# A change to a kernel

A Trainium2 kernel in raw Bass. Each change is traced through the code before it is run; then its result is given, and at the end why.

## The inputs

From the reference program:

~~~python
kernel_name = 'mk_gnn_resnorm_d4_gnn_r32_1c2ccd'
~~~

The reference program's inputs, by name, type and shape:

~~~text
x: float32 [50000, 64]
src: int32 [50000]
dst: int32 [50000]
edge_type_8: int32 [50000]
edge_weight1: float32 [50000, 1]
L1_gnn_W: float32 [8, 64, 64]
L2_gnn_eW1: float32 [129, 128]
L2_gnn_eb1: float32 [128]
L2_gnn_eW2: float32 [128, 128]
L2_gnn_eb2: float32 [128]
L2_gnn_nW1: float32 [192, 128]
L2_gnn_nb1: float32 [128]
L2_gnn_nW2: float32 [128, 64]
L2_gnn_nb2: float32 [64]
L3_gnn_W1: float32 [64, 64]
L3_gnn_b1: float32 [64]
L3_gnn_W2: float32 [64, 64]
L3_gnn_b2: float32 [64]
L3_gnn_W_emb: float32 [64, 64]
L3_gnn_b_emb: float32 [64]
~~~

## The kernel

This version passes the check below. Parts that the changes do not touch are left out, as marked.

~~~python
import itertools
import numpy as np
import concourse.bass as bass
from concourse import mybir
from contextlib import ExitStack
F32 = mybir.dt.float32
F16 = mybir.dt.float16
BF16 = mybir.dt.bfloat16
I32 = mybir.dt.int32
U16 = mybir.dt.uint16
ALU = mybir.AluOpType
ACT = mybir.ActivationFunctionType
AX = mybir.AxisListType
P = 128
N = 50000
D = 64
HID = 128
REL = 8
QUAD = 4
QUADS = 98
ROUNDS = QUADS // 2
QE = QUAD * P
FULLQ = N // QE
RESTQ = N - FULLQ * QE
T = QUADS * QUAD
NR = P * T
PADKEY = NR - 1
CH = 28
CHUNKS = T // CH
CROUNDS = CHUNKS // 2
CW = CH * D
# ... lines 32 to 40 left out
BL = 8
BH = 49
BANKS = 49
RING = 4
SLOTS = 8
UNIT = 28
# ... lines 47 to 50 left out
HELD = 128
# ... lines 52 to 55 left out
XR = 8
# ... lines 57 to 62 left out
WHELD = 64
# ... lines 64 to 74 left out
def rounds(eng, count, body, alone=1):
# ... lines 76 to 82 left out
def prepare(nc, K, src, dst, rel, ew, x, xp):
    with ExitStack() as ctx:
        def sb(name, shape, dt=F32):
            return ctx.enter_context(nc.sbuf_tensor(f"pre_{name}", shape, dt))
        sems = []
        def sem(name):
            sems.append(ctx.enter_context(nc.semaphore(f"pre_{name}")))
            return sems[-1]
        lists = (("src", src, PADKEY), ("dst", dst, PADKEY), ("rel", rel, 0), ("ew", ew, 0))
        raw = [sb(f"raw_{n}", [QUADS, QE], F32 if n == "ew" else I32) for n, _, _ in lists]
# ... lines 93 to 143 left out
        def _(dve):
# ... lines 145 to 157 left out
            nc.vector.tensor_copy(K["iota16"][:, :], iotai[:, 0:T])
# ... lines 159 to 168 left out
            for n, name in enumerate(("src", "dst", "rel", "ew")):
# ... lines 170 to 172 left out
                if n < 2:
                    high, low = K["high_" + name], K["low_" + name]
# ... lines 175 to 178 left out
                    nc.vector.tensor_copy(high[:, :, :], highi[:, :, :]).then_inc(s_v, 1)
# ... lines 180 to 209 left out
def flat(ap):
    return ap[:, :, :].rearrange("p j q -> p (j q)")
class Sorter:
    def __init__(self, nc, K, label, order, name, payload, listing):
        self.nc, self.K, self.label, self.order = nc, K, label, order
        self.listing, self.payload = listing, payload
        self.low, self.high = flat(K["low_" + name]), flat(K["high_" + name])
        self.s = {}
    def sem(self, name):
        if name not in self.s:
            self.s[name] = self.K["semaphore"](f"order_{name}")
        return self.s[name]
# ... lines 222 to 234 left out
        self.prior = sb("prior", [BH, T, BL], I32)
# ... lines 236 to 252 left out
        self.within = sb("within", [1, STEPS], I32)
# ... lines 254 to 256 left out
        self.p_k, self.p_ht, self.p_v = p_k, p_ht, p_v
        self.place = sb("place", [P, T, 4], I32)
        self.target = sb("target", [P, T], I32)
        self.rank = sb("rank", [P, T])
# ... lines 261 to 268 left out
    def step(self, dve, op):
        self.n += 1
        op.then_inc(self.sem("pre"), 1)
        dve.wait_ge(self.sem("pre"), self.n)
    def dve_digits(self, dve):
# ... lines 274 to 276 left out
        nc.vector.tensor_copy(self.low16[:, :], self.low).then_inc(self.sem("pre"), 1)
# ... lines 278 to 305 left out
    def counted(self, c, copy):
        return copy(self.counts[:, c * PARTT:(c + 1) * PARTT, :],
                    self.p_h[c % len(self.p_h)][0:BH, 0:PARTT * BL].rearrange("p (t l) -> p t l", l=BL))
    def act_counts(self, act, c):
        act.wait_ge(self.sem("ph"), c + 1)
        self.counted(c, self.nc.scalar.copy).then_inc(self.sem("counts"), 1)
    def dve_counts(self, dve, c):
        dve.wait_ge(self.sem("ph"), c + 1)
        self.counted(c, self.nc.vector.tensor_copy).then_inc(self.sem("counts"), 1)
    def dve_prefix(self, dve):
        nc, K = self.nc, self.K
# ... lines 317 to 322 left out
        self.nc.tensor.matmul(self.p_s[0:BH, 0:1], self.K["after"][0:BH, 0:BH], self.row[:, :],
                              start=True, stop=True).then_inc(self.sem("base"), 1)
    def dve_starts(self, dve):
        nc, K = self.nc, self.K
# ... lines 327 to 331 left out
        nc.vector.tensor_copy(self.prior[:, 0, :], self.starts[:, :]).then_inc(self.sem("pre"), 1)
# ... lines 333 to 338 left out
    def dve_split(self, dve):
# ... lines 340 to 343 left out
        nc.vector.tensor_copy(prior16[:, :, 1, :], self.upper).then_inc(self.sem("prior"), 1)
    def dve_passed(self, dve):
        nc, K = self.nc, self.K
        self.step(dve, nc.vector.tensor_scalar(self.endi[:, :], self.ends[:, :], -1.0, 0.0, ALU.add, ALU.max))
        self.step(dve, nc.vector.tensor_scalar(self.tilei[:, :], self.endi[:, :], 7, None, ALU.logical_shift_right))
        self.step(dve, nc.vector.tensor_tensor(self.lastb[:, :], self.tilei[:, :], K["bucket"][0:BH, :], ALU.add))
        self.step(dve, nc.vector.tensor_copy(self.endi[:, :], self.lastb[:, :]))
        nc.vector.tensor_scalar(self.groupi[:, 0:1], self.endi[:, BL - 1:BL], 4, None, ALU.logical_shift_right
                                ).then_inc(self.sem("pre"), 1)
        self.n += 1
        self.step(dve, nc.vector.tensor_scalar(self.groupi[:, 1:3], self.endi[:, BL // 2 - 1:BL:BL // 2], 3, None,
                                               ALU.logical_shift_right))
        nc.vector.tensor_scalar(self.group[:, :], self.groupi[:, :], 1.0, None, ALU.add).then_inc(self.sem("group"), 1)
        for l in range(BL):
            op = nc.vector.tensor_scalar(self.begun[:, l, :], K["batch"][0:BH, :], self.ends[:, l:l + 1], None,
                                         ALU.is_ge)
        op.then_inc(self.sem("group"), 1)
        for l in range(BL):
            nc.vector.tensor_scalar(self.passed[:, l, :], K["iota"][0:BH, :], self.lastb[:, l:l + 1], None,
                                    ALU.is_gt).then_inc(self.sem("passed"), 1)
    def pe_steps(self, pe):
        nc, K = self.nc, self.K
# ... lines 366 to 379 left out
    def dve_table(self, dve):
        nc, K, order = self.nc, self.K, self.order
# ... lines 382 to 394 left out
            self.step(dve, nc.vector.tensor_copy(order["keys"][:, part], self.p_j[half][:, 0:T]))
# ... lines 396 to 403 left out
        if "halves" in order:
# ... lines 405 to 412 left out
            halves = order["halves"][0:1, :, :]
            half_i = self.steps_i[:, :].rearrange("p (g k) -> p g k", k=HS)
            half_c = self.clipped[:, :].rearrange("p (g k) -> p g k", k=HS)
            nc.vector.tensor_scalar(halves[:, :, 0:1], half_i[:, :, HS - 1:HS], 1.0, None, ALU.add)
            self.step(dve, nc.vector.tensor_scalar(self.clipped[:, :], self.clipped[:, :], 2, None,
                                                   ALU.logical_shift_right))
            nc.vector.tensor_scalar(halves[:, :, 1:2], half_c[:, :, HS - 1:HS], 1.0, None, ALU.add
# ... lines 420 to 422 left out
        self.step(dve, nc.vector.tensor_scalar(self.clipped[:, :], self.clipped[:, :], 1 if "halves" in order else 3,
# ... lines 424 to 429 left out
        self.step(dve, nc.vector.tensor_copy(order["table"][:, :], self.steps_i[:, :]))
        self.step(dve, nc.vector.tensor_scalar(order["table"][:, :], order["table"][:, :], HELD - 1, None,
# ... lines 432 to 438 stand in the diff
    def dve_payload(self, dve):
        nc, K, place = self.nc, self.K, self.place
        other, third, extra = self.payload
        nc.vector.tensor_copy(place[:, :, 0], flat(K[other])).then_inc(self.sem("place"), 1)
        nc.vector.scalar_tensor_tensor(out=place[:, :, 1], in0=self.low, scalar=float(P), in1=self.high,
                                       op0=ALU.mult, op1=ALU.add).then_inc(self.sem("place"), 1)
        if third == "rel":
            nc.vector.scalar_tensor_tensor(out=place[:, :, 2], in0=flat(K["src"]), scalar=float(REL),
                                           in1=flat(K["rel"]), op0=ALU.mult, op1=ALU.add
                                           ).then_inc(self.sem("place"), 1)
        else:
            nc.vector.tensor_copy(place[:, :, 2], flat(K[third])).then_inc(self.sem("place"), 1)
        if extra is None:
            nc.vector.memset(place[:, :, 3], 0).then_inc(self.sem("place"), 1)
        else:
            nc.vector.tensor_copy(place.bitcast(F32)[:, :, 3], flat(K[extra])).then_inc(self.sem("place"), 1)
    def dve_rank(self, dve, q):
# ... lines 456 to 458 left out
        if q >= 2:
            dve.wait_ge(self.sem("rank"), q - 1)
# ... lines 461 to 466 left out
        op.then_inc(self.sem("rank"), 1)
    def dve_unit(self, dve, u):
# ... lines 469 to 472 left out
        dve.wait_ge(self.sem("rank"), UQ * (u + 1))
# ... lines 474 to 480 left out
        nc.vector.scalar_tensor_tensor(out=self.pos[:, :], in0=self.first[:, :, 0], scalar=256.0,
                                       in1=self.rank[:, part], op0=ALU.mult, op1=ALU.add).then_inc(s_pos, 1)
# ... lines 483 to 493 left out
    def pe_spread(self, pe, q):
        n = len(self.p_k)
        if q >= n:
            pe.wait_ge(self.sem("rank"), q - n + 1)
# ... lines 498 to 508 left out
    def pe_lookup(self, pe, q):
# ... lines 510 to 512 left out
        if u >= len(self.p_v) and q % UQ == 0:
            pe.wait_ge(self.sem("pos"), 8 * (u - len(self.p_v)) + 1)
        for j in range(QUAD):
            t = q * QUAD + j
            at = (t % UNIT) * 2 * BL
# ... lines 518 to 537 left out
def order_sources(nc, K, sort, x, y):
    with ExitStack() as ctx:
        def sb(name, shape, dt=F32):
            return ctx.enter_context(nc.sbuf_tensor(f"s_{name}", shape, dt))
        def ps(name, shape):
            return ctx.enter_context(nc.psum_tensor(f"s_{name}", shape, F32))
        def sem(name):
            return sort.sem(name)
# ... lines 546 to 549 left out
        hot_high = [sb(f"hot_high{h}", [P, QUAD, P], F16) for h in range(2)]
        hot_low = [sb(f"hot_low{h}", [P, QUAD, T], F16) for h in range(2)]
        NX = 4
        LAG = 2
        xc = [sb(f"xc{h}", [P, HC, D]) for h in range(NX)]
# ... lines 555 to 567 stand in the diff
        rows = sb("rows", [9, HID])
        which = sb("which", [9, 3])
        s_bias = sem("bias")
        s_weights = K["semaphore"]("weights")
        s_xp = K["semaphore"]("x_padded")
        sort.p_steps = p_v[0]
        s_hot = sem("hot")
        s_deg = sem("deg")
        s_root = sem("root")
        s_max = sem("max")
        s_degree = sem("degree")
        s_y = sem("y")
        s_xin = [sem(f"xin{h}") for h in range(NX)]
        s_xout = [sem(f"xout{h}") for h in range(NX)]
        s_put = K["slots_dma"]
# ... lines 583 to 589 stand in the diff
        @block.gpsimd
        def _(pool):
            for t in range(T):
# ... lines 593 to 596 left out
        def _(sp):
            sp.wait_ge(s_xp, 16 * (XPARTS + 1))
            for c in range(HCHUNKS + LAG):
                if c < HCHUNKS:
# ... lines 601 to 609 left out
            for h in range(NX):
                sp.wait_ge(s_xout[h], 16 * (HCHUNKS // NX))
        @block.vector
        def _(dve):
# ... lines 614 to 616 left out
            sort.dve_prefix(dve)
            sort.dve_starts(dve)
            sort.dve_split(dve)
# ... lines 620 to 656 stand in the diff
                    if c == 0:
                        dve.wait_ge(s_degree, 3)
                    dve.wait_ge(s_xin[h], 16 * (c // NX + 1))
                    nc.vector.tensor_tensor(xc[h][:, :, :], xc[h][:, :, :],
# ... lines 661 to 670 stand in the diff
            summed, other = K["summed"]
            nc.vector.tensor_tensor(summed[:, :], summed[:, :], other[:, :], ALU.add)
            nc.vector.memset(K["ones3"][:, :], 1.0)
            b = 0
            def step(op):
                nonlocal b
                op.then_inc(s_bias, 1)
                b += 1
                dve.wait_ge(s_bias, b)
# ... lines 680 to 697 left out
            for b3 in range(3):
# ... lines 699 to 701 left out
                if b3 == 0:
                    step(nc.vector.tensor_scalar(rows[:, :], row16[:, :], which[:, 0:1], None, ALU.mult))
                else:
                    step(nc.vector.scalar_tensor_tensor(out=rows[:, :], in0=row16[:, :], scalar=which[:, b3:b3 + 1],
                                                        in1=rows[:, :], op0=ALU.mult, op1=ALU.add))
            step(nc.vector.tensor_copy(to[:, :], rows[:, :]))
        @block.tensor
        def _(pe):
            for c in range(PARTS):
                sort.pe_counts(pe, c)
            sort.pe_base(pe)
# ... lines 713 to 747 stand in the diff
        def ps(name, shape):
            return ctx.enter_context(nc.psum_tensor(f"{label}_{name}", shape, F32))
        sems = []
        def sem(name):
            sems.append(ctx.enter_context(nc.semaphore(f"stair_{name}")))
            return sems[-1]
        msgs = sb("msgs", [P, HELD * D])
        hot = [sb(f"hot{h}", [P, GS, P]) for h in range(2)]
        stage = [sb(f"stage{r}", [P, 512]) for r in range(RING)] if rows is None else None
        blank = sb("blank", [P, 512])
        if wide:
            ring = ps("ring", [P, 2 * RING * 512])
            nodes = K["iota"]
            spare = [ring[:, n * 512:(n + 1) * 512] for n in range(5, 8)]
            s_half = sem("half")
        else:
            ring = ps("ring", [P, RING * 512])
            nodes = ps("nodes", [P, 512])
            spare = [ps(f"spare{n}", [P, 512]) for n in range(3)]
        step = 2 * D if wide else D
        s_land = K["slots_dma"]
        before = K["landed"]()
# ... lines 770 to 779 left out
        if fresh is not None:
# ... lines 781 to 804 left out
            s_keys = sem("keys")
        if rows is not None:
            s_begun = sem("begun")
            if start is not None:
                s_rows = [sem(f"rows{c}") for c in range(ROWPARTS)]
# ... lines 810 to 815 left out
        if turned is not None:
            keyt = sb("keyt", [KS, 7, P], F16)
# ... lines 818 to 827 left out
        if sort is not None:
            sort.digits(sb)
# ... lines 830 to 835 stand in the diff
            y_to = y_out.rearrange("(p t) f -> p (t f)", p=P) if y_out is not None else None
            flat_x = [[msgs[:, (h * len(weights) + n) * 512:(h * len(weights) + n + 1) * 512]
                       for n in range(len(weights))] for h in range(2)]
            p_x = spare[1:1 + len(weights)] if finish is not None else [spare[1]]
            p_x2 = [p_x, [ring[:, 1024:1536], ring[:, 1536:2048]]] if finish is not None else [[spare[1]], [spare[2]]]
            p_o = [ring[:, h * 512:(h + 1) * 512] for h in range(2)]
            s_pflip = sem("pflip")
            s_flat = sem("flat")
# ... lines 844 to 847 left out
        if finish is not None:
            x_in, full = finish
# ... lines 850 to 868 left out
        def bank(m, count=1):
# ... lines 870 to 902 left out
        def _(pool):
            if fresh is not None:
                pool.wait_ge(s_index, 1)
            for i in range(T):
                if i >= HELD and i % SLOTS == 0:
                    pool.wait_ge(s_room, (i - HELD) // SLOTS + 1)
# ... lines 909 to 929 left out
        def _(sp):
            if fresh is not None:
                sp.dma_start(entry[:, :, :].rearrange("p t c -> p (t c)"),
                             fresh.rearrange("(p t) c -> p (t c)", p=P)).then_inc(s_list, 16)
# ... lines 934 to 956 left out
            if conv is not None:
                ends = list(itertools.accumulate(STORED))
                stores = 0
                def store(m, count):
                    sp.wait_ge(s_y, m + count)
                    if finish is None:
                        sp.dma_start(y_to[:, m * 512:(m + count) * 512], bank(m, count)).then_inc(s_yout, 16)
# ... lines 964 to 966 left out
                    sp.dma_start(to_full[0:112, part], bank(m, count)[0:112, :]).then_inc(s_yout, 16)
                    sp.dma_start(to_full[112:LASTP, part], bank(m, count)[112:LASTP, :]).then_inc(s_yout, 16)
                    last = min((m + count) * BL, LASTT) - m * BL
                    if last > 0:
                        sp.dma_start(full[LASTP * T + m * BL:LASTP * T + m * BL + last, :].rearrange(
                            "(a t) f -> a (t f)", a=1), bank(m, count)[LASTP:P, 0:last * D]).then_inc(s_yout, 16)
# ... lines 973 to 983 left out
            if normed is not None:
                for c in range(CHUNKS + 1):
                    if c < CHUNKS:
                        sp.wait_ge(s_norm, c + 1)
                        sp.dma_start(x_out[:, c * CW:(c + 1) * CW], rows[:, c * CW:(c + 1) * CW]).then_inc(s_xout, 16)
# ... lines 989 to 996 left out
        def _(dve):
# ... lines 998 to 1002 left out
            if fresh is not None:
# ... lines 1004 to 1006 left out
                for c in range(QUAD):
                    nc.vector.tensor_scalar(chosen[:, c, :], tiles_of[:, :], K["slots"][0:PART, c:c + 1], None,
                                            ALU.is_equal).then_inc(s_chosen, 1)
# ... lines 1010 to 1014 left out
                for half in range(2):
                    dve.wait_ge(s_pkeys, half + 1)
                    part = slice(half * T, (half + 1) * T)
                    nc.vector.scalar_tensor_tensor(out=order["keys"][:, part], in0=order["keys"][:, part],
                                                   scalar=float(-P), in1=spare[1 + half][:, 0:T],
# ... lines 1020 to 1022 left out
            for g in range(GROUPS):
                if g >= 2:
                    dve.wait_ge(s_group, g - 1)
                nc.vector.tensor_tensor(hot[g % 2][:, :, :], bc(nodes[:, 0:P].unsqueeze(1), [P, GS, P]),
                                        bc(order["keys"][:, g * GS:(g + 1) * GS].unsqueeze(2), [P, GS, P]),
                                        ALU.is_equal).then_inc(s_hot, 1)
                tiles = dve.value_load(order["gates"][0:1, g, 0:1], min_val=1, max_val=T)
                banks = dve.value_load(order["gates"][0:1, g, 1:2], min_val=1, max_val=BANKS)
                dve.wait_ge(s_ready, tiles)
# ... lines 1032 to 1037 stand in the diff
                        nc.vector.tensor_copy(extra16[:, :, a, :], extrat[:, :, :]).then_inc(s_parts, 1)
                        dve.wait_ge(s_parts, 2 * a + 1)
                        if a < 2:
# ... lines 1041 to 1043 left out
                if turned is not None and g == 2:
                    for half, (a, b) in enumerate(((0, 4), (4, 7))):
                        dve.wait_ge(s_pkeyt, half + 1)
                        nc.vector.tensor_copy(keyt[:, a:b, :], spare[1 + half][0:KS, 0:(b - a) * P].rearrange(
                            "p (k e) -> p k e", e=P)).then_inc(s_keyt, 1)
                if sort is not None:
# ... lines 1050 to 1060 left out
                        sort.dve_split(dve)
                    if g == 32:
                        dve.wait_ge(sort.sem("prior"), 1)
# ... lines 1064 to 1069 stand in the diff
                    nc.vector.tensor_reduce(var[m % 2][:, :], of_nodes(sq[m % 2]), AX.X, ALU.add).then_inc(s_var, 1)
                def inverse_of(m):
                    dve.wait_ge(s_std, m + 1)
                    nc.vector.reciprocal(rstd[m % NC][:, :], std[m % 2][:, :]).then_inc(s_rstd, 1)
                for m in range(BANKS):
# ... lines 1075 to 1079 left out
                    if finish is None:
                        nc.vector.scalar_tensor_tensor(out=of_nodes(bank(m)), in0=of_nodes(bank(m)), scalar=0.0,
                                                       in1=bc(K["dinv"][:, m * BL:(m + 1) * BL].unsqueeze(2), [P, BL, D]),
# ... lines 1083 to 1102 left out
            if normed is not None:
                dve.wait_ge(s_group, GROUPS)
                def spread_of(c):
# ... lines 1106 to 1108 left out
                    nc.vector.reciprocal(rstd[c % 2][:, :], std[:, :]).then_inc(s_rstd, 1)
# ... lines 1110 to 1125 left out
        def _(pe):
# ... lines 1127 to 1144 left out
            if wide:
                if fresh is not None:
# ... lines 1147 to 1154 left out
            if extra is not None:
                pe.wait_ge(s_list, 16)
                for c in range(QUAD):
                    mm = flip128(nc, spare[0][0:PART, c * P:(c + 1) * P],
                                 entry.bitcast(F32)[:, c * PART:(c + 1) * PART, 3], K["ident"][:, :])
                mm.then_inc(s_pextra, 1)
# ... lines 1161 to 1167 stand in the diff
                    tile = nc.s_assert_within(
# ... lines 1169 to 1175 stand in the diff
                        moved = bc(moved.unsqueeze(1), [P, 2, D])
# ... lines 1177 to 1182 stand in the diff
                            mm = flip128(nc, spare[1 + half][0:KS, (k - a) * P:(k - a + 1) * P],
                                         order["keys"][:, k * KS:(k + 1) * KS], K["ident"][:, :])
                        mm.then_inc(s_pkeyt, 1)
# ... lines 1186 to 1192 left out
            if conv is not None:
                def flips(m):
                    pe.wait_ge(s_stage, BL * (m + 1))
                    if finish is not None:
# ... lines 1197 to 1199 left out
                    of = (bank(m),) if finish is None else (bank(m), x_held[m % XB][:, :])
# ... lines 1201 to 1221 left out
            if normed is not None:
                if wide:
                    pe.wait_ge(s_stage, BL * BANKS)
                for c in range(CHUNKS):
                    pe.wait_ge(s_norm, c + 1)
                    for n in range(NQ):
# ... lines 1228 to 1230 left out
                        for j in range(2):
                            at = (c * CH + n * QUAD + 2 * j) * D
# ... lines 1233 to 1236 left out
        def _(act):
# ... lines 1238 to 1245 left out
            halves = [0]
            def kept(r, h):
                return ring[:, (2 * r + h) * 512:(2 * r + h + 1) * 512].rearrange("p (t f) -> p t f", f=2 * D)[:, :, 0:D]
            def refill(r, of, s_done):
# ... lines 1250 to 1253 left out
                act.wait_ge(s_half, halves[0])
# ... lines 1255 to 1269 left out
            def bank_out(m):
# ... lines 1271 to 1283 left out
                for k in range(BL):
                    at = (r * BL + k) * step
                    nc.scalar.activation(held[:, k * D:(k + 1) * D], ring[:, at:at + D], ACT.Identity,
                                         scale=scale[:, m * BL + k:m * BL + k + 1]).then_inc(s_stage, 1)
# ... lines 1288 to 1310 left out
            for m in range(BANKS):
# ... lines 1312 to 1318 left out
                if wide and not begins:
# ... lines 1320 to 1324 left out
                if rows is not None:
# ... lines 1326 to 1329 left out
                    load_first(m + 2 * RING)
            if rows is None:
                for r in range(RING):
# ... lines 1333 to 1338 stand in the diff
                    if m == 0:
                        act.wait_ge(s_group, GROUPS)
# ... lines 1341 to 1350 left out
                def root_of(m):
# ... lines 1352 to 1354 left out
                    nc.scalar.activation(std[m % 2][:, :], var[m % 2][:, :], ACT.Sqrt, scale=1.0 / D,
# ... lines 1356 to 1367 left out
            if normed is not None:
# ... lines 1369 to 1376 left out
                def turned_out(c):
                    for n in range(NQ):
# ... lines 1379 to 1382 left out
                        nc.scalar.copy(flat_t[c % 2][:, n * QUAD * D:(n + 1) * QUAD * D],
                                       spare[1 + k % 2][:, 0:QUAD * D]).then_inc(s_turn, 1)
# ... lines 1385 to 1394 left out
def mlp_pass(nc, K, order, region, source, expanded, keyrows, ews, messages, sums, weights):
    with ExitStack() as ctx:
        def sb(name, shape, dt=F32):
            return ctx.enter_context(nc.sbuf_tensor(f"m_{name}", shape, dt))
        def ps(name, shape):
            return ctx.enter_context(nc.psum_tensor(f"m_{name}", shape, F32))
        sems = []
        def sem(name):
            sems.append(ctx.enter_context(nc.semaphore(f"mlp_{name}")))
            return sems[-1]
# ... lines 1405 to 1413 left out
        e1 = [piece(2), piece(3)]
        biased = [piece(4), piece(5)]
        e2 = [piece(6), piece(7)]
        ew = [region.bitcast(BF16)[0:9, 2 * (later + n * QE):2 * (later + n * QE) + QE] for n in range(8, 12)]
# ... lines 1418 to 1426 left out
        before = K["landed"]()
# ... lines 1428 to 1430 left out
        s_ew = [sem(f"ew{r}") for r in range(4)]
# ... lines 1432 to 1437 left out
        s_step = sem("step")
# ... lines 1439 to 1443 left out
        s_e1 = sem("e1")
# ... lines 1445 to 1542 left out
        def _(dve):
            nc.vector.memset(blank[:, :], 0.0).then_inc(s_blank, 1)
            nc.vector.tensor_copy(nodes[:, 0:P], K["iota"][:, 0:P]).then_inc(s_nodes, 1)
            def turned(g):
# ... lines 1547 to 1549 left out
                nc.vector.tensor_scalar(hot[g % HOTS][:, :, :].rearrange("p k e -> p (k e)"), keyrow[g % HOTS][:, :],
                                        K["slots"][:, 0:1], None, ALU.is_equal).then_inc(s_turned, 1)
# ... lines 1552 to 1570 left out
            def one_hots(g):
                if g >= HOTS:
                    dve.wait_ge(s_half, 2 * (g - HOTS) + 2)
                nc.vector.tensor_tensor(hot[g % HOTS][:, :, :], bc(nodes[:, 0:P].unsqueeze(1), [P, GS, P]),
                                        bc(order["keys"][:, g * GS:(g + 1) * GS].unsqueeze(2), [P, GS, P]),
                                        ALU.is_equal).then_inc(s_hot, 1)
# ... lines 1577 to 1581 left out
                    tiles = dve.value_load(order["halves"][0:1, e, 0:1], min_val=1, max_val=T)
# ... lines 1583 to 1589 left out
        def _(pe):
# ... lines 1591 to 1593 left out
            for g in range(GROUPS):
                _, at = nc.values_load_multi_w_load_instructions(
                    order["expand"][0:1, g * GS:(g + 1) * GS], [mybir.EngineType.PE], min_val=0,
                    max_val=((T - 1) * D << 16) + (RING * BL - 1) * D,
# ... lines 1598 to 1610 left out
            def turn(q):
# ... lines 1612 to 1614 left out
                at = q % (2 * XR) * QUAD * P
# ... lines 1616 to 1642 left out
            for g in range(GROUPS):
                _, at = nc.values_load_multi_w_load_instructions(
                    table[:, g * GS:(g + 1) * GS], [mybir.EngineType.PE], min_val=0,
                    max_val=((RING * QUAD - 1) * HID << 16) + (WHELD - 1) * HID,
# ... lines 1647 to 1663 left out
        def _(act):
# ... lines 1665 to 1682 left out
            def first(q):
# ... lines 1684 to 1686 left out
                nc.scalar.activation(e1[q % 2], p_1[:, :], ACT.Silu, bias=weights["b1"][:, 0:1]).then_inc(s_e1, 1)
# ... lines 1688 to 1717 left out
def place_and_relate(nc, K, sort, x, agg, x1, xw, wall):
    with ExitStack() as ctx:
        def sb(name, shape, dt=F32):
            return ctx.enter_context(nc.sbuf_tensor(f"d_{name}", shape, dt))
        def ps(name, shape):
            return ctx.enter_context(nc.psum_tensor(f"d_{name}", shape, F32))
        sems = []
        def sem(name):
            sems.append(ctx.enter_context(nc.semaphore(f"relate_{name}")))
            return sems[-1]
# ... lines 1728 to 1742 left out
        p_k = [ps("p_k", [P, QUAD, P])]
        p_ht = [ps("p_ht", [P, QUAD, P])]
        p_v = [ps("p_v", [P, 512])]
# ... lines 1746 to 1768 left out
        before = K["landed"]()
# ... lines 1770 to 1820 left out
        def _(dve):
# ... lines 1822 to 1826 left out
            def norm(c, n):
# ... lines 1828 to 1853 left out
                if n == 6:
                    dve.wait_ge(s_std, c + 1)
                    nc.vector.reciprocal(rstd[:, :], std[:, :]).then_inc(s_w, 1)
# ... lines 1857 to 1955 left out
def node_pass(nc, label, K, kind, ins, outs, weights=None, copy=None, turned=None):
    dense = kind in ("mlp", "conv1", "conv2")
    conv = kind in ("conv1", "conv2")
    normed = kind != "conv1"
    NQ = CH // QUAD
    NS = 2 * NQ
    with ExitStack() as ctx:
        def sb(name, shape, dt=F32):
            return ctx.enter_context(nc.sbuf_tensor(f"{label}_{name}", shape, dt))
        def ps(name, shape):
            return ctx.enter_context(nc.psum_tensor(f"{label}_{name}", shape, F32))
        sems = []
        def sem(name):
            sems.append(ctx.enter_context(nc.semaphore(f"node_{name}")))
            return sems[-1]
# ... lines 1971 to 1996 left out
        if turned is not None:
# ... lines 1998 to 2001 left out
            flat = [sb(f"flat{h}", [P, CW]) for h in range(2)]
# ... lines 2003 to 2027 left out
        def _(sp):
# ... lines 2029 to 2049 left out
            def store_turned(c, h):
                sp.wait_ge(s_t, (c + 1) * NQ)
                sp.dma_start(chunk_of(turned, c), flat[h][:, :]).then_inc(s_tout[h], 16)
# ... lines 2053 to 2092 left out
        def _(dve):
# ... lines 2094 to 2108 left out
            def scale(c, h):
                dve.wait_ge(s_std, c + 1)
                nc.vector.reciprocal(rstd[h][:, :], std[:, :]).then_inc(s_rstd if kind == "norm" else s_w, 1)
# ... lines 2112 to 2117 left out
            def scaled(c, h):
                dve.wait_ge(s_x3, c + 1)
                nc.vector.tensor_tensor(result[1][h][:, :, :], result[0][h][:, :, :],
                                        scale_of("dinv", c), ALU.mult).then_inc(s_done, 1)
# ... lines 2122 to 2131 left out
            def finish(c, h, n, written):
# ... lines 2133 to 2144 left out
            def body(i, first, last):
# ... lines 2146 to 2154 left out
                for h in range(2):
                    c = i * 2 + h
                    if not normed:
# ... lines 2158 to 2160 left out
                        nc.vector.tensor_tensor(result[0][h][:, :, :], value[h][:, :, :],
                                                scale_of("dinv", c), ALU.mult).then_inc(s_done, 1)
# ... lines 2163 to 2211 left out
        def _(act):
# ... lines 2213 to 2217 left out
            def root(c):
# ... lines 2219 to 2239 left out
            def out_of(i, k, first):
                m, c, h, b, n = place(i, k)
                act.wait_ge(s_q, m + 1)
                if n == 0 and not (first and k < NS):
                    act.wait_ge(s_c if normed else s_done, c - 1)
# ... lines 2245 to 2369 left out
def gnn(nc, x, src, dst, rel, ew, W, eW1, eb1, eW2, eb2, nW1, nb1, nW2, nb2, W1, b1, W2, b2, We, be, out):
    def table(name, rows=NR, width=D):
        return nc.dram_tensor(name, [rows, width], F32, kind="Internal").ap()
    xp = table("x_padded")
    y0 = table("y0")
    x1 = table("x1")
    x2 = table("x2")
    x2t = table("x2_turned")
# ... lines 2378 to 2380 left out
    xw = table("x_by_relation", NR * REL)
    listing = {n: nc.dram_tensor(f"list_{n}", [NR, 4], I32, kind="Internal").ap() for n in ("S", "D")}
# ... lines 2383 to 2388 left out
    with ExitStack() as ctx:
        def sb(name, shape, dt=F32):
            return ctx.enter_context(nc.sbuf_tensor(name, shape, dt))
        K = {name: sb(name, shape) for name, shape in (
            ("ident", [P, P]), ("before", [P, P]), ("after", [P, P]), ("iota", [P, STEPS]), ("slots", [P, QUAD]),
            ("bucket", [P, BL]), ("ones", [P, T]), ("eps", [P, 1]),
            ("dis", [P, T]), ("dinv", [P, T]), ("zero", [88, 2 * D]))}
# ... lines 2396 to 2404 left out
        K["iota16"] = sb("iota16", [P, T], F16)
# ... lines 2406 to 2411 left out
        orders = {n: {"index": {c: sb(f"index_{n}{c}", [P, T], I32) for c in columns},
# ... lines 2413 to 2415 left out
        orders["S"]["halves"] = sb("halves", [1, 2 * GROUPS, 2], U16)
        orders["S"]["half_banks"] = sb("half_banks", [1, BANKS, 2], U16)
        orders["S"]["expand"] = sb("expand", [1, STEPS], I32)
# ... lines 2419 to 2451 left out
                 (spread["2"][:, :], b2.partition_broadcast(P)), (spread["emb"][:, :], be.partition_broadcast(P)))
        K["loads"] = loads
# ... lines 2454 to 2460 stand in the diff
            order["prior16"] = prior16
        prepare(nc, K, src, dst, rel, ew, x, xp)
        sorts = {n: Sorter(nc, K, n.lower(), orders[n], key, payload, listing[n])
                 for n, key, payload in (("S", "src", ("dst", "src", "ew")), ("D", "dst", ("src", "rel", None)))}
        order_sources(nc, K, sorts["S"], xp, y0)
        stair_pass(nc, "e0", K, orders["S"], 0, y0, agg0, fresh=listing["S"], sort=sorts["D"], extra=ews, turned=keyrows)
        place_and_relate(nc, K, sorts["D"], xp, agg0, x1, xw, wall)
# ... lines 2468 to 2474 stand in the diff
        node_pass(nc, "n3", K, "mlp", [x2, sums2, x2t], [x3, y3],
                  weights={"Wx": wnx, "Wa": wna, "b1": bn1, "W": wn2, "b": bias16["n2"]})
        holding = ctx.enter_context(ExitStack())
        rows = holding.enter_context(nc.sbuf_tensor("rows_late", [P, T * D], F32))[:, :]
        stair_pass(nc, "e3", K, orders["D"], 0, y3, None, start=y3, scale=K["dinv"], rows=rows,
                   conv=([w1], spread["1"][:, :], y4), wide=True)
        stair_pass(nc, "e4", K, orders["D"], 0, y4, None, scale=K["dinv"], rows=rows,
                   conv=([w2, wemb], spread["2"][:, :], None), finish=(x3, out), wide=True)
_INS = ["x", "src", "dst", "edge_type_8", "edge_weight1", "L1_gnn_W", "L2_gnn_eW1", "L2_gnn_eb1",
# ... lines 2484 to 2502 left out
~~~

## The check

Each version is built for the chip and then run in the instruction-level simulator with its race detector on. The run must end, and the outputs must be finite and agree with the reference within bounds. A version can fail by a data race, a semaphore race, a deadlock, NaN or inf, wrong values, a read of memory that it has not written, or a refusal by the build. The simulator fills memory that was never written with NaN and refuses most reads of bytes that still belong to an earlier tile.

## Change 1, to the kernel above

~~~diff
--- before.py
+++ after.py
@@ -432,7 +432,7 @@
                                                ALU.bitwise_and))
         self.step(dve, nc.vector.tensor_scalar(order["table"][:, :], order["table"][:, :], 6, None,
                                                ALU.logical_shift_left))
-        self.step(dve, nc.vector.tensor_scalar(self.within[:, :], self.within[:, :], 22 if "halves" in order else 23, None,
+        self.step(dve, nc.vector.tensor_scalar(self.within[:, :], self.within[:, :], 22, None,
                                                ALU.logical_shift_left))
         nc.vector.tensor_tensor(order["table"][:, :], self.within[:, :], order["table"][:, :], ALU.bitwise_or
                                 ).then_inc(self.sem("steps"), 1)
@@ -555,13 +555,15 @@
         p_k = [ps(f"p_k{h}", [P, QUAD, P]) for h in range(2)]
         p_ht = [ps(f"p_ht{h}", [P, QUAD, P]) for h in range(2)]
         p_v = [ps(f"p_v{h}", [P, 512]) for h in range(2)]
-        p_deg = [ps(f"p_deg{n}", [P, 512]) for n in range(2)]
+        p_deg = ps("p_deg", [P, 512])
+        p_base = ps("p_base", [P, 512])
         parts = [slice(c * PARTT, (c + 1) * PARTT) for c in range(PARTS)]
         sort.digits(sb)
         sort.histogram(sb, [hot_h[:, part, :] for part in parts], [hot_l[:, part, :] for part in parts], work,
-                       p_v, [p[:, :, :].rearrange("p a b -> p (a b)") for p in p_k], p_deg[0])
+                       p_v, [p[:, :, :].rearrange("p a b -> p (a b)") for p in p_k], p_base)
         sort.placing(sb, lambda t: hot_h[:, t, :], lambda u: hot_l[:, u * UNIT:(u + 1) * UNIT, :], p_k, p_ht, p_v)
         degree = sb("degree", [P, T])
+        present = sb("present", [P, T])
         part16 = sb("part16", [3, D], BF16)
         kept = sb("kept", [3, D])
         row16 = sb("row16", [9, HID], BF16)
@@ -583,7 +585,7 @@
         before = K["landed"]()
         inner = ctx.enter_context(ExitStack())
         block = inner.enter_context(nc.Block())
-        keys = ((flat(K["high_src"]), flat(K["low_src"])), (flat(K["high_dst"]), flat(K["low_dst"])))
+        high, low = flat(K["high_src"]), flat(K["low_src"])
         HCHUNKS = T // HC
         def half_chunk(table, c):
             return table.rearrange("(p t) f -> p (t f)", p=P)[:, c * HC * D:(c + 1) * HC * D]
@@ -620,37 +622,33 @@
             sort.dve_payload(dve)
             def degree_hots(m):
                 h = m % 2
-                high, low = keys[m // QUADS]
                 if m >= 2:
                     dve.wait_ge(s_deg, m - 1)
                 for j in range(QUAD):
-                    t = m % QUADS * QUAD + j
+                    t = m * QUAD + j
                     nc.vector.tensor_scalar(hot_high[h][:, j, :], K["iota16"][:, 0:P], high[:, t:t + 1], None,
                                             ALU.is_equal)
                     op = nc.vector.tensor_scalar(hot_low[h][:, j, :], K["iota16"][:, :], low[:, t:t + 1], None,
                                                  ALU.is_equal)
                 op.then_inc(s_hot, 1)
+            scaled = 0
             for q in range(QUADS):
                 sort.dve_rank(dve, q)
-                degree_hots(q)
+                if q < QUADS // 2:
+                    degree_hots(2 * q)
+                    degree_hots(2 * q + 1)
                 if (q + 1) % UQ == 0:
                     sort.dve_unit(dve, q // UQ)
-            dve.wait_ge(sem("prior"), 1)
-            sort.dve_passed(dve)
-            sort.dve_table(dve)
-            present = sort.rank
-            scaled = 0
-            for q in range(QUADS):
-                degree_hots(QUADS + q)
-                if q == 2:
-                    nc.vector.tensor_scalar(present[:, :], p_deg[0][:, 0:T], 0.5, None, ALU.is_gt).then_inc(s_degree, 1)
-                    nc.vector.tensor_scalar(degree[:, :], p_deg[0][:, 0:T], 1.0, None, ALU.max).then_inc(s_max, 1)
-                if q == 5:
+                if q == QUADS // 2 + 1:
+                    dve.wait_ge(s_deg, QUADS)
+                    nc.vector.tensor_scalar(present[:, :], p_deg[:, 0:T], 0.5, None, ALU.is_gt).then_inc(s_degree, 1)
+                    nc.vector.tensor_scalar(degree[:, :], p_deg[:, 0:T], 1.0, None, ALU.max).then_inc(s_max, 1)
+                if q == QUADS // 2 + 3:
                     dve.wait_ge(s_root, 1)
                     nc.vector.reciprocal(degree[:, :], degree[:, :]).then_inc(s_degree, 1)
                     dve.wait_ge(s_degree, 2)
                     nc.vector.tensor_tensor(K["dis"][:, :], degree[:, :], present[:, :], ALU.mult).then_inc(s_degree, 1)
-                if q >= 8 and q % 3 == 2 and scaled < HCHUNKS:
+                if q >= QUADS // 2 + 5 and q % 3 != 2 and scaled < HCHUNKS:
                     c = scaled
                     scaled += 1
                     h = c % NX
@@ -661,10 +659,9 @@
                                             bc(K["dis"][:, c * HC:(c + 1) * HC].unsqueeze(2), [P, HC, D]), ALU.mult
                                             ).then_inc(s_y, 1)
             assert scaled == HCHUNKS
-            dve.wait_ge(s_deg, 2 * QUADS)
-            nc.vector.tensor_scalar(K["dinv"][:, :], p_deg[1][:, 0:T], 1.0, None, ALU.add).then_inc(s_max, 1)
-            dve.wait_ge(s_root, 2)
-            nc.vector.reciprocal(K["dinv"][:, :], K["dinv"][:, :])
+            dve.wait_ge(sem("prior"), 1)
+            sort.dve_passed(dve)
+            sort.dve_table(dve)
             wemb, biases = K["residual"], K["biases"]
             dve.wait_ge(s_weights, 16 * len(K["loads"]))
             nc.vector.tensor_tensor(wemb[:, :], wemb[:, :], K["ident"][:, :], ALU.add)
@@ -713,35 +710,33 @@
             pe.wait_ge(sem("prior"), 1)
             def degree_sums(m):
                 pe.wait_ge(s_hot, m + 1)
-                q = m % QUADS
                 for j in range(QUAD):
-                    mm = nc.tensor.matmul(p_deg[m // QUADS][:, 0:T], hot_high[m % 2][:, j, :], hot_low[m % 2][:, j, :],
-                                          start=q == 0 and j == 0, stop=q == QUADS - 1 and j == QUAD - 1)
+                    mm = nc.tensor.matmul(p_deg[:, 0:T], hot_high[m % 2][:, j, :], hot_low[m % 2][:, j, :],
+                                          start=m == 0 and j == 0, stop=m == QUADS - 1 and j == QUAD - 1)
                 mm.then_inc(s_deg, 1)
             sort.pe_spread(pe, 0)
             for q in range(QUADS):
                 if q + 1 < QUADS:
                     sort.pe_spread(pe, q + 1)
                 sort.pe_lookup(pe, q)
-                degree_sums(q)
+                if q < QUADS // 2:
+                    degree_sums(2 * q)
+                    degree_sums(2 * q + 1)
             sort.pe_steps(pe)
-            for q in range(QUADS):
-                degree_sums(QUADS + q)
         @block.scalar
         def _(act):
             for c in range(PARTS):
                 sort.act_counts(act, c)
             for q in range(QUADS):
                 sort.act_hott(act, q)
-            act.wait_ge(s_max, 1)
-            nc.scalar.activation(degree[:, :], degree[:, :], ACT.Sqrt).then_inc(s_root, 1)
-            act.wait_ge(s_max, 2)
-            nc.scalar.activation(K["dinv"][:, :], K["dinv"][:, :], ACT.Sqrt).then_inc(s_root, 1)
+                if q == QUADS // 2 + 2:
+                    act.wait_ge(s_max, 1)
+                    nc.scalar.activation(degree[:, :], degree[:, :], ACT.Sqrt).then_inc(s_root, 1)
         inner.close()
         clear(nc, list(sort.s.values()))
         sort.forget()
 def stair_pass(nc, label, K, order, column, source, sums, fresh=None, sort=None, extra=None, turned=None,
-               start=None, scale=None, rows=None, normed=None, conv=None, finish=None, wide=False):
+               start=None, scale=None, rows=None, normed=None, conv=None, finish=None, wide=False, count=None):
     with ExitStack() as ctx:
         def sb(name, shape, dt=F32):
             return ctx.enter_context(nc.sbuf_tensor(f"{label}_{name}", shape, dt))
@@ -830,6 +825,15 @@
             sort.histogram(sb, [sb(f"part_h{r}", [P, PARTT, BH], BF16)[:, :, :] for r in range(2)],
                            [sb(f"part_l{r}", [P, PARTT, BL], BF16)[:, :, :] for r in range(2)], work,
                            spare[0:1], spare[1:3], spare[0])
+        if count is not None:
+            count_high, count_low = count
+            hot_high = [sb(f"hot_high{h}", [P, QUAD, P], F16) for h in range(2)]
+            hot_low = [sb(f"hot_low{h}", [P, QUAD, T], F16) for h in range(2)]
+            p_deg = spare[0]
+            s_counted = sem("counted")
+            s_deg = sem("deg")
+            s_degree = sem("degree")
+            s_root = sem("root")
         begins = start is not None or rows is not None
         if conv is not None:
             weights, bias, y_out = conv
@@ -1032,6 +1036,17 @@
                 dve.wait_ge(s_free, banks)
                 dve.wait_ge(s_hot, g + 1)
                 dve.sem_inc(s_go, 1)
+                if count is not None:
+                    for m in (2 * g, 2 * g + 1):
+                        if m >= 2:
+                            dve.wait_ge(s_deg, m - 1)
+                        for j in range(QUAD):
+                            t = m * QUAD + j
+                            nc.vector.tensor_scalar(hot_high[m % 2][:, j, :], K["iota16"][:, 0:P],
+                                                    count_high[:, t:t + 1], None, ALU.is_equal)
+                            op = nc.vector.tensor_scalar(hot_low[m % 2][:, j, :], K["iota16"][:, :],
+                                                         count_low[:, t:t + 1], None, ALU.is_equal)
+                        op.then_inc(s_counted, 1)
                 if extra is not None and g == 0:
                     dve.wait_ge(s_extrat, 1)
                     for a in range(3):
@@ -1064,6 +1079,11 @@
                         sort.dve_passed(dve)
                     if g == 35:
                         sort.dve_table(dve)
+            if count is not None:
+                dve.wait_ge(s_deg, QUADS)
+                nc.vector.tensor_scalar(K["dinv"][:, :], p_deg[:, 0:T], 1.0, None, ALU.add).then_inc(s_degree, 1)
+                dve.wait_ge(s_root, 1)
+                nc.vector.reciprocal(K["dinv"][:, :], K["dinv"][:, :])
             if conv is not None:
                 def variance_of(m):
                     dve.wait_ge(s_sq, m + 1)
@@ -1161,7 +1181,7 @@
             for g in range(GROUPS):
                 _, at = nc.values_load_multi_w_load_instructions(
                     order["table"][0:1, g * GS:(g + 1) * GS], [mybir.EngineType.PE], min_val=0,
-                    max_val=((RING * BL - 1) * step << 16) + (HELD - 1) * D,
+                    max_val=((RING * BL - 1) * D << 16) + (HELD - 1) * D,
                     skip_runtime_bounds_check_because="both parts are masked to their rings before they are stored")
                 pe.wait_ge(s_go, g + 1)
                 for k in range(GS):
@@ -1169,7 +1189,7 @@
                         at[k] & 0xffff, 0, (HELD - 1) * D,
                         skip_runtime_bounds_check_because="the tile is masked to the ring before it is stored")
                     bucket = nc.s_assert_within(
-                        at[k] >> 16, 0, (RING * BL - 1) * step,
+                        at[k] >> (15 if wide else 16), 0, (RING * BL - 1) * step,
                         skip_runtime_bounds_check_because="the bucket is masked to the ring before it is stored")
                     moved = msgs[:, bass.ds(tile, D)]
                     if wide:
@@ -1177,6 +1197,13 @@
                     mm = nc.tensor.matmul(ring[:, bass.ds(bucket, step)], hot[g % 2][:, k, :],
                                           moved, start=False, stop=False, skip_group_check=True)
                 mm.then_inc(s_group, 1)
+                if count is not None:
+                    for m in (2 * g, 2 * g + 1):
+                        pe.wait_ge(s_counted, m + 1)
+                        for j in range(QUAD):
+                            mm = nc.tensor.matmul(p_deg[:, 0:T], hot_high[m % 2][:, j, :], hot_low[m % 2][:, j, :],
+                                                  start=m == 0 and j == 0, stop=m == QUADS - 1 and j == QUAD - 1)
+                        mm.then_inc(s_deg, 1)
                 if turned is not None and g == 1:
                     for half, (a, b) in enumerate(((0, 4), (4, 7))):
                         for k in range(a, b):
@@ -1333,6 +1360,9 @@
                     act.wait_ge(s_store[r], 16 * ((BANKS - 1 - r) // RING + 1))
             if extra is not None:
                 act.wait_ge(s_extra, 48)
+            if count is not None:
+                act.wait_ge(s_degree, 1)
+                nc.scalar.activation(K["dinv"][:, :], K["dinv"][:, :], ACT.Sqrt).then_inc(s_root, 1)
             if conv is not None:
                 def flat_out(m):
                     act.wait_ge(s_pflip, m + 1)
@@ -2454,7 +2484,9 @@
         sorting = ctx.enter_context(ExitStack())
         def sorted_by(name, shape, dt=F32):
             return sorting.enter_context(nc.sbuf_tensor(name, shape, dt))
-        for name in ("src", "dst", "rel", "ew", "high_src", "low_src", "high_dst", "low_dst"):
+        for name in ("high_dst", "low_dst"):
+            K[name] = sb(name, [P, QUAD, QUADS])
+        for name in ("src", "dst", "rel", "ew", "high_src", "low_src"):
             K[name] = sorted_by(name, [P, QUAD, QUADS])
         prior16 = sorted_by("prior16", [BH, T, 2, BL], BF16)
         for order in orders.values():
@@ -2468,7 +2500,8 @@
         sorting.close()
         holding = ctx.enter_context(ExitStack())
         rows = holding.enter_context(nc.sbuf_tensor("rows", [P, T * D], F32))[:, :]
-        stair_pass(nc, "e1", K, orders["D"], 2, xw, None, fresh=listing["D"], start=x1, rows=rows, normed=(x2, x2t), wide=True)
+        stair_pass(nc, "e1", K, orders["D"], 2, xw, None, fresh=listing["D"], start=x1, rows=rows, normed=(x2, x2t),
+                   count=(flat(K["high_dst"]), flat(K["low_dst"])))
         mlp_pass(nc, K, orders["S"], rows, x2, x2s, keyrows, ews, messages, sums2,
                  weights={"W1": we1, "w1d": we1d16, "W2": we2, "b1": be1, "b2": be2})
         holding.close()
~~~

### Trace

1. The diff, in order.
- `dve_table`: the shift of `within` becomes 22 for both orders.
- `order_sources`: `p_deg` pair becomes one `p_deg` plus `p_base`; new `present`; only source keys counted; two degree quads per `q` in the first half; `dis` chain at q = 50 and 52, scaling from q = 54; `dve_passed`/`dve_table` go after the loop; `dinv` chain removed; PE and ACT loops follow.
- `stair_pass`: new `count` with `hot_high`, `hot_low`, `spare[0]` as `p_deg`, four semaphores; DVE, PE and ACT pieces; decode `>> 15` if wide.
- `gnn`: `high_dst`, `low_dst` move to the long-lived stack; e1 loses `wide=True` and gets `count`.

2. Table encoding. Does every consumer agree with shift 22? The ring has RING*BL = 32 buckets, so `within` goes to 31. Shift 22 is bucket*64 << 16. The tile part is 127 << 6 = 8128, below 32768, so bit 15 is always clear. Non-wide e0 and e1 take `>> 16`: 31*64 = 1984 = (RING*BL-1)*step. Wide e3 and e4 take `>> 15`: bucket*128 plus bit 15, which is 0; the last is 3968 = 31*128. The new `max_val` is 1984 << 16 plus 8128, which matches both. The encoding holds; S already used 22.

3. PSUM of `order_sources`. `p_k` 2, `p_ht` 2, `p_v` 2, `p_deg` 1, `p_base` 1 make 8 banks of [P, 512] fp32. Degree sums no longer share the histogram's `p_s` bank, so `start=m == 0 and j == 0` clears only `p_deg`'s bits, by the Trainium skill on PSUM a whole bank. One group of 98 quads runs in that bank.

4. Does the doubled degree work lock DVE against PE? At q = 0, m = 0 and 1 wait for nothing. At q = 1, m = 2 waits `s_deg` 1 and m = 3 waits 2; PE supplies both in iteration 0 after `pe_spread(1)` and `pe_lookup(0)`. At q = 48, m = 97 waits 96, from PE iteration 47. That PE iteration needs `pe_spread(48)`, whose wait is rank 48-2+1 = 47, and `dve_rank(46)` already gave it. Lookup's printed wait at a unit start is `8 * (u - 2) + 1` on `pos`: at q = 14, u = 2 it asks 1, given by `dve_unit(0)` after q = 6. No cycle in the printed lines; other waits of lookup are left out.

5. The `dis` chain. At q = 50 DVE waits `s_deg` 98; m = 97 is in PE iteration 48, so it arrives. It writes `present` and `degree` and raises `s_max`. ACT, after `act_hott(51)`, waits `s_max` 1 and raises `s_root`. DVE at q = 52 waits `s_root`. Could ACT hold back `dve_rank(51)`? ACT has finished hott 51 before its wait, and `s_max` comes from q = 50, earlier still. `dve_rank(54)` needs hott 52, after the square root, which is already free to run. `s_degree` counts present 1, reciprocal 2, product 3; waits of 2 and then 3 on the first chunk order the reads.

6. Does `assert scaled == HCHUNKS` survive? The old slots were q = 8, 11, ..., 95, which are 30, so HCHUNKS is at most 30. The new range 54..97 holds 44 values, less 14 with q%3 == 2 (56..95), again 30. The assertion holds.

7. The moved `dve_passed`/`dve_table`. `pe_steps` uses `p_v[0]` and is still after PE's lookup loop; DVE still runs `dve_passed` after all units. ACT no longer waits behind anything there. `present` was `sort.rank` and now has its own bytes, so nothing aliases it.

8. e1's counting. Who writes `high_dst`? `prepare`, under the same K name; allocation on `ctx` precedes the sorted names, and `sorting.close()` leaves it alive. The layout and F32 dtype are unchanged. GROUPS must be 49 for 2*g+1 to reach 97: T = 392, and the passing order uses g up to 35 with `BANKS` 49. Exact GROUPS is in a left-out line.

At g = 0 DVE gives `s_go`, then hots m = 0, 1. PE runs group 0, then waits `s_counted` 1 and 2. At g = 1, m = 2 waits `s_deg` 1, from PE group 0; m = 3 waits 2, likewise. At g = 48 m = 97 waits 96, from group 47. `s_go` g+1 always precedes group g's counts, so no cycle. Slot m % 2 is reused only after the sums of m-2 finished, and increments are on the matmul and last one-hot.

9. Is `spare[0]` free in e1? The printed users are `extra`, `sort` and the conv forms, all absent; fresh keys use `spare[1 + half]`, and normed uses `spare[1 + k % 2]`. Non-wide banks are ring 4, nodes 1, spare 3, so `p_deg` has its own bank. Hidden fresh lines may use it earlier, before the DVE reaches group 0; those lines are left out.

10. The tail. DVE waits `s_deg` 98, writes `dinv`, raises `s_degree`; ACT after its bank loop takes the root; DVE waits `s_root` and inverts. Does ACT's bank loop need later DVE work? The printed s_store waits are only under `rows is None`, and all `s_go` increments precede the tail. The first readers of `dinv` are n3, e3 and e4, after e1's end. It closes.

11. Non-wide e1 with `rows`. `nodes` is a PSUM bank, the only PSUM input of the one-hot `tensor_tensor`, which the Trainium skill on PSUM permits. The normed PE wait on `s_stage` is only for wide, whose spares lie in the ring; separate spares need none. Whether every left-out refill line serves rows without wide cannot be seen.

12. Space. Long-lived growth is 2*392*4 = 3136 bytes; e1 adds 2048 + 6272 and `order_sources` 1568. The totals cannot be formed from printed lines. fp16 one-hots with F32 pointer scalars are legal on VectorE.

13. Forecast: no printed line fails. The riskiest new access is the DVE read of `p_deg` in `spare[0]`, closed by `dve.wait_ge(s_deg, QUADS)`; the residual risk is SBUF space in the late passes and hidden non-wide row handling. A pass is expected.

Verdict before the run: it passes the check (chance of passing: 70 in 100).

### Result

The version passed the check. It also gave the right result on a Trainium2 chip.

## Why change 1 passed

A near version failed with a data race:

~~~text
PsumBankConflict: PSUM bank conflict (core 0): PE WRITE(e1_ring) and the earlier Activation WRITE(e1_ring) both use PSUM bank 1, partitions 0-31, and nothing orders them: the earlier instruction is Activation instruction #801 and engine PE is only synchronized with Activation instructions through #800.
Prior Instruction I-49135 : ACT TensorCopy wait:S[stair_rows0]>=16 out=[dt.float32@e1_ring_set+512:[[2048, 128], [1, 512]]] in=[dt.float32@rows_set+512:[[25088, 128], [1, 512]]]  update:S[stair_free]++1
[cut]
~~~

From that version to this one:

~~~diff
--- before.py
+++ after.py
@@ -433,5 +433,5 @@
         self.step(dve, nc.vector.tensor_scalar(order["table"][:, :], order["table"][:, :], 6, None,
                                                ALU.logical_shift_left))
-        self.step(dve, nc.vector.tensor_scalar(self.within[:, :], self.within[:, :], 22 if "halves" in order else 23, None,
+        self.step(dve, nc.vector.tensor_scalar(self.within[:, :], self.within[:, :], 22, None,
                                                ALU.logical_shift_left))
         nc.vector.tensor_tensor(order["table"][:, :], self.within[:, :], order["table"][:, :], ALU.bitwise_or
@@ -1182,5 +1182,5 @@
                 _, at = nc.values_load_multi_w_load_instructions(
                     order["table"][0:1, g * GS:(g + 1) * GS], [mybir.EngineType.PE], min_val=0,
-                    max_val=((RING * BL - 1) * step << 16) + (HELD - 1) * D,
+                    max_val=((RING * BL - 1) * D << 16) + (HELD - 1) * D,
                     skip_runtime_bounds_check_because="both parts are masked to their rings before they are stored")
                 pe.wait_ge(s_go, g + 1)
@@ -1190,5 +1190,5 @@
                         skip_runtime_bounds_check_because="the tile is masked to the ring before it is stored")
                     bucket = nc.s_assert_within(
-                        at[k] >> 16, 0, (RING * BL - 1) * step,
+                        at[k] >> (15 if wide else 16), 0, (RING * BL - 1) * step,
                         skip_runtime_bounds_check_because="the bucket is masked to the ring before it is stored")
                     moved = msgs[:, bass.ds(tile, D)]
~~~

e1 lost `wide=True` while keeping order D, so its `step` fell from 128 to 64 and its ring from eight banks to four. The offset comes from D's table, which before stored buckets shifted by 23, a stride of 128.

In the near version e1 still decoded `at[k] >> 16` to bucket*128. Bucket 4, which belongs to bank 0 (4*64 = 256), landed at 512, the start of bank 1. DVE passes PE on after `dve.wait_ge(s_free, banks)`, and that count covers only the banks the group should use. The message fits: ACT's copy of `rows` to `e1_ring` at 512 raises `stair_free`, and PE is ordered only through ACT #800, not #801. The PE instruction is cut off, so its bucket is likely 4 to 7.

Here shift 22 stores a stride of 64, so non-wide e1 gets bucket*64, at most 1984, inside the bank it waited for. `at[k] >> (15 if wide else 16)` doubles that to 128 for e3 and e4, up to 3968; the largest tile part, 8128, leaves bit 15 clear.

The deciding rule, that two engines' accesses to one PSUM bank and quadrant must be ordered, comes from the message and the Trainium skill on PSUM; the strides come from the code.

The trace in hindsight. The forecast was right. Step 2 decided it: stride 64 for e1, 128 for e3 and e4. Step 13 nevertheless named the `p_deg` read as the riskiest access; the near run points to the table's stride instead. Step 9 is false in "The printed users are `extra`, `sort` and the conv forms": the printed conv lines take `spare[1]`, `spare[2]` and `ring`, never `spare[0]`; the bank is still free in e1. The other numbers recount correctly, 30 scaling slots and `s_deg` 96 among them. Steps 4, 8, 9, 11 and 12 rested partly on left-out lines: lookup waits, GROUPS, early fresh code, non-wide refills and space. The pass settles these for the build and simulator, and the chip result was right too.

To carry over. When a pass switches ring layout but keeps a precomputed offset table, recompute the stored stride and each decoder's shift for every pass that reads that table, and check each offset stays in the bank whose release was awaited.
